# A change to a kernel

A Trainium2 kernel in raw Bass. Each change is traced through the code before it is run; then its result is given, and at the end why.

## The inputs

From the reference program:

~~~python
kernel_name = 'mk_adj_resnorm_d2_adj_r2_271b53'
~~~

The reference program's inputs, by name, type and shape:

~~~text
x: float32 [8, 1024, 128]
adj: float32 [1024, 1024]
L0_gnn_others_weight: float32 [128, 128]
L0_gnn_self_weight: float32 [128, 128]
L0_gnn_att_weight: float32 [256, 1]
L1_gnn_w3_w: float32 [128, 256]
L1_gnn_w3_b: float32 [128]
L1_gnn_u3_w: float32 [128, 128]
L1_gnn_u3_b: float32 [128]
L1_gnn_w4_w: float32 [128, 256]
L1_gnn_w4_b: float32 [128]
L1_gnn_w5_w: float32 [128, 256]
L1_gnn_w5_b: float32 [128]
L1_gnn_u5_w: float32 [128, 128]
L1_gnn_u5_b: float32 [128]
~~~

## The kernel

This version passes the check below. Parts that the changes do not touch are left out, as marked.

~~~python
from contextlib import ExitStack
from concourse import mybir
F32 = mybir.dt.float32
F32R = mybir.dt.float32r
ALU = mybir.AluOpType
ACT = mybir.ActivationFunctionType
AX_X = mybir.AxisListType.X
P = 128
NEG_BIG = -9000000000000000.0
ALPHA = 0.1
EPS = 1e-5
STEPS = 5
def two_layers(nc, x, adj, others_w, self_w, att_w, w3, w3_b, u3, u3_b, w4, w4_b, w5, w5_b, u5, u5_b, out):
    B, N, D = x.shape
    assert D == P and N % (2 * P) == 0 and B % 2 == 0
    NT = N // P
    HT = NT // 2
    H = N // 2
    assert H * 4 == 2048
    PAIRS = B // 2
    with ExitStack() as top:
        def psum(name):
            return top.enter_context(nc.psum_tensor(name, [P, H], F32))
        def sem(name):
            return top.enter_context(nc.semaphore(name))
        def sb(name, shape, dt=F32, ctx=top):
            return ctx.enter_context(nc.sbuf_tensor(name, shape, dt))
        bank = [psum(f"bank{i}") for i in range(8)]
        adjT = sb("adjT", [P, NT, N], F32R)
        x1 = sb("x1", [P, B, NT, D])
        ident = sb("ident", [P, P])
        minus_half = sb("minus_half", [P, NT])
        bias_in = sb("bias_in", [P, 5])
        bias = sb("bias", [P, 3])
# ... lines 35 to 37 left out
        with ExitStack() as l0:
            def sb0(name, shape, dt=F32):
                return sb(name, shape, dt, l0)
# ... lines 41 to 48 stand in the diff
            empty = sb0("empty", [P, NT])
            w_in = sb0("w_in", [P, 3, 2 * D])
            u_in = sb0("u_in", [P, 2, D])
# ... lines 52 to 55 left out
            att = sb0("att", [P, 2])
            att_rep = sb0("att_rep", [P, D])
            wa = sb0("wa", [P, 2])
# ... lines 59 to 68 stand in the diff
            nmx = sb0("nmx", [P, NT])
            wexp = sb0("wexp", [P, NT])
            dw = sb0("dw", [P, NT])
# ... lines 72 to 77 left out
            yT = sb0("yT", [P, N])
# ... lines 79 to 81 left out
            yc = sb0("yc", [P, NT, D])
            ysq = sb0("ysq", [P, NT, D])
            yvar = sb0("yvar", [P, NT])
# ... lines 85 to 91 stand in the diff
            setup_dve = sem("setup_dve")
            setup_pe = sem("setup_pe")
            adj_turned = sem("adj_turned")
# ... lines 95 to 103 stand in the diff
            c_ready = sem("c_ready")
            v_ready = sem("v_ready")
            h_in_psum = sem("h_in_psum")
# ... lines 107 to 110 left out
            prob_used = sem("prob_used")
# ... lines 112 to 118 left out
            yT_ready = sem("yT_ready")
            y_in_psum = sem("y_in_psum")
            y_copied = sem("y_copied")
# ... lines 122 to 127 left out
            yrs_ready = sem("yrs_ready")
            x1_ready = sem("x1_ready")
            N_SMALL = 3 + 2 + 2 + 2 + 5
# ... lines 131 to 141 stand in the diff
                            sp.dma_start(x_in[:, s, :, :], x[2 * k + 2 + s].rearrange("(t p) f -> p t f", p=P))\
                              .then_inc(x_loaded[s], 16)
                @block.gpsimd
                def _(pool):
                    pool.memset(ident[:], 0.0).then_inc(const_ready, 1)
# ... lines 147 to 149 left out
                    pool.affine_select(out=ident[:], in_=ident[:], compare_op=ALU.not_equal, fill=1.0, base=0,
                                       pattern=[[-1, P]], channel_multiplier=1).then_inc(const_ready, 1)
                    def split_g(b, half):
                        t = slice(half * HT, half * HT + HT)
                        pool.wait_ge(hs_ready, 2 * b + half + 1)
                        pool.wait_ge(wexp_ready, 2 * b + half + 1)
                        pool.tensor_tensor(g[:, t, :], hs[:, t, :],
                                           wexp[:, t].unsqueeze(2).broadcast_to([P, HT, D]), ALU.mult)\
                            .then_inc(g_ready, 1)
                        pool.wait_ge(ghi_ready, 2 * b + half + 1)
                        pool.tensor_tensor(g_lo[:, t, :], g[:, t, :], g_hi[:, t, :].bitcast(F32), ALU.subtract)\
                            .then_inc(glo_ready, 1)
                    def norm(b):
                        pool.wait_ge(ymean_ready, b + 1)
                        pool.tensor_tensor(yc[:], y[:], ymean[:].unsqueeze(2).broadcast_to([P, NT, D]),
                                           ALU.subtract).then_inc(yc_ready, 1)
                        pool.wait_ge(yve_ready, b + 1)
                        pool.tensor_tensor(yrs[:], yve[:], minus_half[:], ALU.pow).then_inc(yrs_ready, 1)
                        pool.wait_ge(yrs_ready, b + 1)
                        pool.tensor_tensor(x1[:, b, :, :], yc[:], yrs[:].unsqueeze(2).broadcast_to([P, NT, D]),
                                           ALU.mult).then_inc(x1_ready, 1)
# ... lines 171 to 180 stand in the diff
                    for i, w in enumerate((w3, w4, w5)):
                        act.dma_start(w_in[:, i, :], w).then_inc(small_loaded, 16)
# ... lines 183 to 185 left out
                    act.dma_start(ws[:], self_w).then_inc(small_loaded, 16)
                    for i in range(2):
# ... lines 188 to 206 stand in the diff
                            if not first:
                                act.wait_ge(prob_used, 2 * b + half - 1)
                            for q in range(HT):
                                jt = half * HT + q
                                act.activation(prob[:, jt, :], logit[:, q, :], ACT.Exp, bias=nmx[:, jt:jt + 1],
                                               accum_out=ssum[:, jt:jt + 1]).then_inc(prob_ready, 1)
                            act.wait_ge(dw_ready, 2 * b + half + 1)
                            act.activation(wexp[:, half * HT:half * HT + HT], dw[:, half * HT:half * HT + HT],
                                           ACT.Exp).then_inc(wexp_ready, 1)
                    def round_g(b):
                        for half in range(2):
                            t = slice(half * HT, half * HT + HT)
                            act.wait_ge(g_ready, 2 * b + half + 1)
                            act.activation(g_hi[:, t, :], g[:, t, :], ACT.Identity).then_inc(ghi_ready, 1)
                    def copy_y(b):
# ... lines 222 to 243 stand in the diff
                    square(B - 2)
                    copy_y(B - 1)
                    square(B - 1)
                @block.vector
                def _(dve):
# ... lines 249 to 252 left out
                    dve.tensor_tensor(gates[:, W34, :], left[:, 0, :], right[:, 0, :], ALU.add)
                    dve.tensor_tensor(gates[:, W4, :], left[:, 1, :], right[:, 1, :], ALU.add)
                    dve.tensor_tensor(gates[:, W5, :], left[:, 2, :], right[:, 2, :], ALU.add).then_inc(setup_dve, 1)
                    dve.wait_ge(setup_dve, 1)
                    dve.tensor_tensor(gates[:, W34, :], gates[:, W34, :], gates[:, W4, :], ALU.subtract)
                    dve.tensor_tensor(bias[:, 0:2], bias_in[:, 0:2], bias_in[:, 3:4].broadcast_to([P, 2]), ALU.add)
                    dve.tensor_tensor(bias[:, 2:3], bias_in[:, 2:3], bias_in[:, 4:5], ALU.add)
                    dve.wait_ge(const_ready, 4)
                    dve.tensor_tensor(ysum[:, 0:1], att[:, 0:1], att[:, 1:2], ALU.add).then_inc(setup_dve, 1)
                    dve.wait_ge(setup_dve, 2)
                    dve.tensor_scalar(att_rep[:], att_rep[:], ysum[:, 0:1], None, ALU.mult).then_inc(setup_dve, 1)
                    dve.wait_ge(setup_pe, 1)
                    dve.tensor_copy(woT[:], bank[4][:, 0:D]).then_inc(setup_dve, 1)
                    dve.wait_ge(setup_pe, 2)
                    dve.tensor_copy(gate_hi[:, 0:4, :].rearrange("p a d -> p (a d)"), bank[5][:]).then_inc(setup_dve, 1)
                    dve.tensor_copy(gate_hi[:, 4, :], bank[6][:, 0:D]).then_inc(setup_dve, 1)
                    dve.wait_ge(setup_dve, 6)
                    dve.tensor_tensor(gate_lo[:, 0:4, :].rearrange("p a d -> p (a d)"), bank[5][:],
                                      gate_hi[:, 0:4, :].rearrange("p a d -> p (a d)").bitcast(F32), ALU.subtract)
                    dve.tensor_tensor(gate_lo[:, 4, :], bank[6][:, 0:D], gate_hi[:, 4, :].bitcast(F32), ALU.subtract)
# ... lines 273 to 340 stand in the diff
                            t = slice(half * HT, half * HT + HT)
                            dve.wait_ge(wexp_ready, 2 * b + half + 1)
                            dve.tensor_tensor(rs[:, t], wexp[:, t], deg[:, t], ALU.mult).then_inc(s_step, 1)
                            dve.wait_ge(s_step, 6 * b + 3 * half + 1)
                            dve.tensor_tensor(rs[:, t], rs[:, t], ssum[:, t], ALU.add).then_inc(s_step, 1)
                            dve.wait_ge(s_step, 6 * b + 3 * half + 2)
                            dve.reciprocal(rs[:, t], rs[:, t]).then_inc(s_step, 1)
                            dve.wait_ge(s_step, 6 * b + 3 * half + 3)
                            dve.wait_ge(h_in_psum, 2 * b + half + 1)
# ... lines 350 to 390 stand in the diff
                    pe.wait_ge(setup_dve, 3)
                    pe.transpose(bank[4][:, 0:D], wo[:], ident[:]).then_inc(setup_pe, 1)
                    for a in range(4):
                        pe.transpose(bank[5][:, a * D:(a + 1) * D], gates[:, a, :], ident[:])
                    pe.transpose(bank[6][:, 0:D], gates[:, 4, :], ident[:]).then_inc(setup_pe, 1)
# ... lines 396 to 426 stand in the diff
                            i = pe.matmul(bT[0][:, q:q + 1], xT[:, s, at + 1:at + 2 * P:2], wa[:, 1:2],
                                          start=False, stop=True)
                        i.then_inc(c_in_psum, 1)
                    def project(b, s, first=False):
                        for half in range(2):
                            if not first:
                                pe.wait_ge(hs_ready, 2 * b + half - 1)
                            for q in range(HT):
                                at = (half * HT + q) * P
# ... lines 436 to 444 stand in the diff
                            if jt % HT == 0:
                                pe.wait_ge(hs_ready, 2 * b + jt // HT + 1)
                            i = pe.matmul(bO[0][:], hs[:, jt, :], prob[:, jt, :], start=False, stop=(jt == NT - 1))
                            if jt % HT == HT - 1:
                                i.then_inc(prob_used, 1)
                        for jt in range(NT):
                            if jt % HT == 0:
                                pe.wait_ge(glo_ready, 2 * b + jt // HT + 1)
                            pe.matmul(bO[1][:], g_hi[:, jt, :], mask[:, jt, :], start=False, stop=False)
                            i = pe.matmul(bO[1][:], g_lo[:, jt, :], mask[:, jt, :], start=False, stop=(jt == NT - 1))
                        i.then_inc(o_in_psum, 1)
                    def turn_back(b):
                        for half in range(2):
# ... lines 458 to 483 stand in the diff
        with ExitStack() as l1:
            def sb1(name, shape, dt=F32):
                return sb(name, shape, dt, l1)
            hN_hi = [sb1(f"hN_hi_{s}", [P, NT, D], F32R) for s in "AB"]
            hN_lo = [sb1(f"hN_lo_{s}", [P, NT, D], F32R) for s in "AB"]
            hT = [sb1(f"hT_{s}", [P, N]) for s in "AB"]
            hT_hi = [sb1(f"hT_hi_{s}", [P, N], F32R) for s in "AB"]
            hT_lo = [sb1(f"hT_lo_{s}", [P, N], F32R) for s in "AB"]
            m_hi = [sb1(f"m_hi_{u}", [P, H], F32R) for u in UNITS]
            m_lo = [sb1(f"m_lo_{u}", [P, H], F32R) for u in UNITS]
            r = [sb1(f"r_{u}", [P, H]) for u in UNITS]
            z = [sb1(f"z_{u}", [P, H]) for u in UNITS]
            cand = [sb1(f"cand_{u}", [P, H]) for u in UNITS]
            rh_hi = [sb1(f"rh_hi_{u}", [P, H], F32R) for u in UNITS]
            rh_lo = [sb1(f"rh_lo_{u}", [P, H], F32R) for u in UNITS]
# ... lines 499 to 504 stand in the diff
                return [sem(f"{name}_{'AB'[u // 2]}{u % 2}") for u in UNITS]
            m_done = per_unit("m_done")
# ... lines 507 to 542 left out
            def half_cols(u):
                return slice((u % 2) * H, (u % 2) * H + H)
            def half_tiles(u):
                return slice((u % 2) * HT, (u % 2) * HT + HT)
            def flat(ap):
                return ap.rearrange("p t d -> p (t d)")
            def rounds(eng, body, close):
                with eng.Fori(0, PAIRS - 1) as pair:
                    with eng.Fori(1, STEPS) as step:
                        body(pair * STEPS + step, pair * (STEPS - 1) + step)
                    close(pair, pair * STEPS + STEPS, True)
                with eng.Fori(1, STEPS) as step:
                    body(step + (PAIRS - 1) * STEPS, step + (PAIRS - 1) * (STEPS - 1))
                close(PAIRS - 1, PAIRS * STEPS, False)
            with nc.Block() as block:
                @block.sync
                def _(sp):
                    def store(pair):
                        for u in (2, 3, 0, 1):
                            sp.wait_ge(normal, count(u, pair))
                            sp.dma_start(out[2 * pair + u // 2].rearrange("(t p) f -> p t f", p=P)[:, half_tiles(u), :],
                                         y[u][:]).then_inc(stored, 16)
                    sp.sem_inc(y_free, 1)
                    with sp.Fori(0, PAIRS) as pair:
                        store(pair)
                        sp.wait_ge(stored, 4 * 16 * pair + 4 * 16)
                        sp.sem_inc(y_free, 1)
                    sp.wait_ge(stored, 4 * 16 * PAIRS)
                @block.gpsimd
                def _(pool):
                    def split_hT(u, n):
# ... lines 574 to 576 left out
                        pool.tensor_scalar(hT_hi[s][:, c], hT[s][:, c], 1.0, 1.0, ALU.mult, ALU.mult).then_inc(hT_hi_done[u], 1)
# ... lines 578 to 580 left out
                    def centre(u, pair):
                        pool.wait_ge(mean_done, count(u, pair))
                        pool.tensor_tensor(y[u][:], y[u][:], stat[:, u, MEAN, :].unsqueeze(2).broadcast_to([P, HT, D]),
                                           ALU.subtract).then_inc(centred, 1)
                    def normalise(u, pair):
# ... lines 586 to 589 left out
                        pool.tensor_tensor(y[u][:], y[u][:], stat[:, u, RS, :].unsqueeze(2).broadcast_to([P, HT, D]),
                                           ALU.mult).then_inc(normal, 1)
# ... lines 592 to 608 left out
                def _(act):
                    def round_m(u, n):
                        act.wait_ge(m_done[u], n)
                        act.activation(m_hi[u][:], bM[u % 2][:], ACT.Identity).then_inc(m_hi_done[u], 1)
                    def reset_gate(u, n):
                        act.wait_ge(r_in_psum[u], n)
                        act.activation(r[u][:], bG[u % 2][:], ACT.Sigmoid, bias=bias[:, 1:2]).then_inc(r_done[u], 1)
                    def update_gate(u, n):
                        act.wait_ge(z_in_psum[u], n)
                        act.activation(z[u][:], bG[u % 2][:], ACT.Sigmoid, bias=bias[:, 0:1]).then_inc(z_done[u], 1)
                    def candidate(u, n):
                        act.wait_ge(cand_in_psum[u], n)
                        act.activation(cand[u][:], bC[u % 2][:], ACT.Tanh, bias=bias[:, 2:3]).then_inc(cand_done[u], 1)
                    def round_h(u, turns):
                        act.wait_ge(turned[u], turns)
                        act.activation(flat(hN_hi[u // 2][:, half_tiles(u), :]), bX[u % 2][:], ACT.Identity)\
                           .then_inc(hN_hi_done[u], 1)
                    def start(u, b, pair, replaces=True):
                        act.activation(hN_hi[u // 2][:, half_tiles(u), :], x1[:, b, half_tiles(u), :], ACT.Identity)\
# ... lines 628 to 631 left out
                        act.activation(hT[u // 2][:, half_cols(u)], bX[u % 2][:], ACT.Identity).then_inc(h_done[u], 1)
                    def square(u, pair):
                        act.wait_ge(centred, count(u, pair))
                        act.activation(ysq[u % 2][:], y[u][:], ACT.Square).then_inc(squared, 1)
# ... lines 636 to 658 left out
                    def close(pair, n, more):
# ... lines 660 to 668 left out
                        square(2, pair)
                        square(3, pair)
                        if more:
                            round_m(2, n + 1)
                            start(0, 2 * pair + 2, pair + 1)
                            start(1, 2 * pair + 2, pair + 1)
# ... lines 675 to 680 stand in the diff
                    round_m(3, 1)
                    rounds(act, body, close)
                @block.vector
                def _(dve):
                    def rest_of_m(u, n):
                        dve.wait_ge(m_hi_done[u], n)
                        dve.tensor_tensor(m_lo[u][:], bM[u % 2][:], m_hi[u][:].bitcast(F32), ALU.subtract)\
                           .then_inc(m_lo_done[u], 1)
                    def reset_h(u, n):
                        dve.wait_ge(r_done[u], n)
                        dve.tensor_tensor(r[u][:], r[u][:], hT[u // 2][:, half_cols(u)], ALU.mult).then_inc(rh_done[u], 1)
# ... lines 692 to 694 left out
                        dve.tensor_tensor(rh_lo[u][:], r[u][:], rh_hi[u][:].bitcast(F32), ALU.subtract)\
                           .then_inc(rh_lo_done[u], 1)
                    def new_h(u, n, final=False):
                        h = hT[u // 2][:, half_cols(u)]
                        dve.wait_ge(cand_done[u], n)
                        dve.tensor_tensor(cand[u][:], cand[u][:], h, ALU.subtract).then_inc(diff_done[u], 1)
                        dve.wait_ge(diff_done[u], n)
                        dve.tensor_tensor(cand[u][:], cand[u][:], z[u][:], ALU.mult).then_inc(zdiff_done[u], 1)
                        dve.wait_ge(zdiff_done[u], n)
                        if final:
                            dve.tensor_tensor(cand[u][:], cand[u][:], h, ALU.add).then_inc(last_h, 1)
                        else:
                            dve.tensor_tensor(h, cand[u][:], h, ALU.add).then_inc(h_done[u], 1)
                    def rest_of_h(u, n):
                        dve.wait_ge(hN_hi_done[u], n + 1)
                        t = half_tiles(u)
                        dve.tensor_tensor(flat(hN_lo[u // 2][:, t, :]), bX[u % 2][:],
                                          flat(hN_hi[u // 2][:, t, :]).bitcast(F32), ALU.subtract)\
                           .then_inc(hN_lo_done[u], 1)
                    def start(u, b, n):
# ... lines 715 to 717 left out
                        dve.tensor_tensor(hN_lo[u // 2][:, t, :], x1[:, b, t, :], hN_hi[u // 2][:, t, :].bitcast(F32),
                                          ALU.subtract).then_inc(hN_lo_done[u], 1)
                    def residual(u, b, pair):
                        dve.wait_ge(last_turned, count(u, pair))
                        dve.wait_ge(y_free, pair + 1)
                        dve.tensor_tensor(y[u][:], bX[u % 2][:].rearrange("p (t d) -> p t d", d=D),
                                          x1[:, b, half_tiles(u), :], ALU.add).then_inc(y_done, 1)
                    def mean(u, pair):
                        dve.wait_ge(y_done, count(u, pair))
                        dve.tensor_reduce(stat[:, u, SUM, :], y[u][:], AX_X, ALU.add).then_inc(sum_done, 1)
                        dve.wait_ge(sum_done, count(u, pair))
                        dve.tensor_scalar(stat[:, u, MEAN, :], stat[:, u, SUM, :], 1.0 / D, None, ALU.mult)\
                           .then_inc(mean_done, 1)
                    def variance(u, pair):
                        dve.wait_ge(squared, count(u, pair))
                        dve.tensor_reduce(stat[:, u, SQ, :], ysq[u % 2][:], AX_X, ALU.add).then_inc(sq_done, 1)
                        dve.wait_ge(sq_done, count(u, pair))
                        dve.tensor_scalar(stat[:, u, VE, :], stat[:, u, SQ, :], 1.0 / D, EPS, ALU.mult, ALU.add)\
                           .then_inc(ve_done, 1)
# ... lines 737 to 791 left out
                def _(pe):
                    def adjacency(u, n, k0, k1):
                        s, dst = u // 2, bM[u % 2][:]
                        for k in range(k0, k1):
                            part, jt = (hN_hi, k) if k < NT else (hN_lo, k - NT)
                            if jt % HT == 0 and u % 2 == 0:
                                done = hN_hi_done if k < NT else hN_lo_done
                                pe.wait_ge(done[2 * s + jt // HT], n)
# ... lines 800 to 919 left out
~~~

## The check

Each version is built for the chip and then run in the instruction-level simulator with its race detector on. The run must end, and the outputs must be finite and agree with the reference within bounds. A version can fail by a data race, a semaphore race, a deadlock, NaN or inf, wrong values, a read of memory that it has not written, or a refusal by the build. The simulator fills memory that was never written with NaN and refuses most reads of bytes that still belong to an earlier tile.

## Change 1, to the kernel above

~~~diff
--- before.py
+++ after.py
@@ -41,8 +41,8 @@
             adj_in = x1[:, 0:NT // 2 * 2, :, :].rearrange("p b t d -> p (b t d)")\
                 .rearrange("p (t n) -> p t n", n=N)
             neg = sb0("neg", [P, NT, H])
-            mask_raw = sb0("mask_raw", [P, 2, H])
             mask = sb0("mask", [P, NT, H], F32R)
+            part = sb0("part", [P, NT, NT])
             deg = sb0("deg", [P, NT])
             neg_max = sb0("neg_max", [P, NT])
             hi_neg = sb0("hi_neg", [P, NT])
@@ -59,10 +59,11 @@
             wa_rep = sb0("wa_rep", [P, D])
             x_in = sb0("x_in", [P, 2, NT, D])
             xT = sb0("xT", [P, 2, N])
-            s_row = sb0("s_row", [P, 2, H])
+            s_row = sb0("s_row", [P, N])
             v_row = sb0("v_row", [P, 2, 2, H])
             c_raw = sb0("c_raw", [P, HT])
-            c_col = sb0("c_col", [P, 2, 2, HT])
+            c_lr = sb0("c_lr", [P, 2, HT])
+            c_col = sb0("c_col", [P, NT])
             logit = sb0("logit", [P, 4, H])
             prob = sb0("prob", [P, NT, H])
             mx = sb0("mx", [P, NT])
@@ -85,7 +86,7 @@
             yve = sb0("yve", [P, NT])
             yrs = sb0("yrs", [P, NT])
             bT, bH, bV, bO = bank[0:2], bank[2:4], bank[4:6], bank[6:8]
-            adj_loaded = sem("adj_loaded")
+            adj_loaded = [sem(f"adj_loaded_{i}") for i in range(NT)]
             small_loaded = sem("small_loaded")
             x_loaded = [sem("x_loaded_even"), sem("x_loaded_odd")]
             const_ready = sem("const_ready")
@@ -95,9 +96,10 @@
             adjT_copied = sem("adjT_copied")
             masks_made = sem("masks_made")
             masks_done = sem("masks_done")
+            masks_reduced = sem("masks_reduced")
             xT_in_psum = sem("xT_in_psum")
-            xT_copied = [sem("xT_copied_0"), sem("xT_copied_1")]
-            v_in_psum = sem("v_in_psum")
+            xT_copied = sem("xT_copied")
+            s_in_psum = sem("s_in_psum")
             s_copied = sem("s_copied")
             c_in_psum = sem("c_in_psum")
             c_step = sem("c_step")
@@ -131,11 +133,11 @@
             with nc.Block() as block:
                 @block.sync
                 def _(sp):
-                    for q in range(NT):
-                        sp.dma_start(adj_in[:, q, :], adj[q * P:(q + 1) * P, :]).then_inc(adj_loaded, 16)
                     for s in range(2):
                         sp.dma_start(x_in[:, s, :, :], x[s].rearrange("(t p) f -> p t f", p=P))\
                           .then_inc(x_loaded[s], 16)
+                    for q in range(NT):
+                        sp.dma_start(adj_in[:, q, :], adj[q * P:(q + 1) * P, :]).then_inc(adj_loaded[q], 16)
                     with sp.Fori(0, PAIRS - 1) as k:
                         for s in range(2):
                             sp.wait_ge(xT_in_psum, 4 * k + 2 * s + 2)
@@ -171,10 +173,10 @@
                         pool.wait_ge(x1_ready, b + 1)
                     split_g(0, 0)
                     split_g(0, 1)
-                    with pool.Fori(1, B) as b:
-                        split_g(b, 0)
-                        split_g(b, 1)
-                        norm(b - 1)
+                    with pool.Fori(0, B - 1) as b:
+                        split_g(b + 1, 0)
+                        split_g(b + 1, 1)
+                        norm(b)
                     norm(B - 1)
                 @block.scalar
                 def _(act):
@@ -188,19 +190,19 @@
                         act.dma_start(att[:, i:i + 1], att_w[i * D:(i + 1) * D, :]).then_inc(small_loaded, 16)
                     for i, w in enumerate((w3_b, w4_b, w5_b, u3_b, u5_b)):
                         act.dma_start(bias_in[:, i:i + 1], w.rearrange("(p a) -> p a", a=1)).then_inc(small_loaded, 16)
-                    for n in range(2 * NT):
-                        jt, half = n // 2, n % 2
-                        act.wait_ge(adj_turned, n + 1)
-                        act.activation(adjT[:, jt, half * H:(half + 1) * H], bank[n % 4][:], ACT.Identity)\
-                           .then_inc(adjT_copied, 1)
-                    def prepare(b, s, first=False):
-                        act.wait_ge(xT_in_psum, 2 * b + 1)
-                        if not first:
-                            act.wait_ge(yT_ready, 2 * b - 3)
-                        act.activation(xT[:, s, 0:H], bT[0][:], ACT.Identity).then_inc(xT_copied[0], 1)
-                        for t in range(2):
-                            act.wait_ge(v_in_psum, 2 * b + t + 1)
-                            act.activation(s_row[:, t, :], bV[t][:], ACT.Identity).then_inc(s_copied, 1)
+                    act.sem_inc(y_copied, 2)
+                    def copy_x(b, s, first=False):
+                        for half in range(2):
+                            act.wait_ge(xT_in_psum, 2 * b + half + 1)
+                            if not first:
+                                act.wait_ge(yT_ready, 2 * b + half - 3)
+                            act.activation(xT[:, s, half * H:half * H + H], bT[half][:], ACT.Identity)\
+                               .then_inc(xT_copied, 1)
+                    def copy_rows(b):
+                        for half in range(2):
+                            act.wait_ge(s_in_psum, 2 * b + half + 1)
+                            act.activation(s_row[:, half * H:half * H + H], bV[half][:], ACT.Identity)\
+                               .then_inc(s_copied, 1)
                     def exponentials(b, first=False):
                         for half in range(2):
                             act.wait_ge(nmx_ready, 2 * b + half + 1)
@@ -222,22 +224,32 @@
                         for half in range(2):
                             act.wait_ge(y_in_psum, 2 * b + half + 1)
                             act.activation(y[:, half * HT:half * HT + HT, :].rearrange("p t d -> p (t d)"),
-                                           bT[half][:], ACT.Identity).then_inc(y_copied, 1)
+                                           bO[half][:], ACT.Identity).then_inc(y_copied, 1)
                     def square(b):
                         act.wait_ge(yc_ready, b + 1)
                         act.activation(ysq[:], yc[:], ACT.Square).then_inc(ysq_ready, 1)
-                    prepare(0, 0, first=True)
+                    for b in range(2):
+                        copy_x(b, b, first=True)
+                        if b:
+                            act.wait_ge(v_ready, 2)
+                        copy_rows(b)
+                    for n in range(2 * NT):
+                        it, half = n // 2, n % 2
+                        act.wait_ge(adj_turned, n + 1)
+                        act.activation(adjT[:, half * HT:half * HT + HT, it * P:(it + 1) * P],
+                                       bO[half][:].rearrange("p (t i) -> p t i", i=P), ACT.Identity)\
+                           .then_inc(adjT_copied, 1)
                     exponentials(0, first=True)
-                    prepare(1, 1, first=True)
                     round_g(0)
                     with act.Fori(0, PAIRS - 1) as k:
                         for s in range(2):
-                            b = 2 * k + 1 + s
-                            exponentials(b)
-                            prepare(b + 1, s)
-                            copy_y(b - 1)
-                            round_g(b)
-                            square(b - 1)
+                            b = 2 * k + s
+                            exponentials(b + 1)
+                            copy_x(b + 2, s)
+                            copy_y(b)
+                            copy_rows(b + 2)
+                            round_g(b + 1)
+                            square(b)
                     exponentials(B - 1)
                     copy_y(B - 2)
                     round_g(B - 1)
@@ -273,68 +285,34 @@
                     dve.wait_ge(setup_pe, 3)
                     dve.tensor_copy(wa[:], bank[7][:, 0:2])
                     dve.tensor_copy(wa_rep[:], bank[7][:, D:2 * D]).then_inc(setup_dve, 1)
-                    for n in range(2 * NT):
-                        jt, half = n // 2, n % 2
-                        dve.wait_ge(adjT_copied, n + 1)
-                        src = adjT[:, jt, half * H:(half + 1) * H].bitcast(F32)
-                        if half == 0:
-                            dve.tensor_scalar(neg[:, jt, :], src, 0.0, NEG_BIG, ALU.is_le, ALU.mult)\
-                               .then_inc(masks_made, 1)
-                            dve.wait_ge(masks_made, n + 1)
-                            dve.tensor_reduce(neg_max[:, jt:jt + 1], neg[:, jt, :], AX_X, ALU.max)
-                        else:
-                            dve.tensor_scalar(mask_raw[:, jt % 2, :], src, 0.0, None, ALU.is_gt)\
-                               .then_inc(masks_made, 1)
-                            dve.wait_ge(masks_made, n + 1)
-                            dve.tensor_reduce(deg[:, jt:jt + 1], mask_raw[:, jt % 2, :], AX_X, ALU.add)\
-                               .then_inc(masks_done, 1)
-                            dve.wait_ge(masks_done, 4 * jt + 1)
-                            dve.tensor_scalar(hi_neg[:, jt:jt + 1], deg[:, jt:jt + 1], 0.0, NEG_BIG,
-                                              ALU.is_le, ALU.mult).then_inc(masks_done, 1)
-                            dve.wait_ge(masks_done, 4 * jt + 2)
-                            dve.tensor_tensor(empty[:, jt:jt + 1], hi_neg[:, jt:jt + 1], neg_max[:, jt:jt + 1],
-                                              ALU.max).then_inc(masks_done, 1)
-                            dve.wait_ge(masks_done, 4 * jt + 3)
-                            dve.tensor_scalar(empty[:, jt:jt + 1], empty[:, jt:jt + 1], 0.0, None, ALU.is_lt)\
-                               .then_inc(masks_done, 1)
-                            dve.wait_ge(masks_done, 4 * jt + 4)
-                            dve.tensor_scalar(mask[:, jt, :], mask_raw[:, jt % 2, :], empty[:, jt:jt + 1], None,
-                                              ALU.max)
-                            dve.scalar_tensor_tensor(out=deg[:, jt:jt + 1], in0=empty[:, jt:jt + 1],
-                                                     scalar=float(H), in1=deg[:, jt:jt + 1],
-                                                     op0=ALU.mult, op1=ALU.max)
-                    def prepare(b, s):
-                        dve.wait_ge(xT_in_psum, 2 * b + 2)
-                        dve.tensor_copy(xT[:, s, H:N], bT[1][:]).then_inc(xT_copied[1], 1)
+                    def rows(b, s):
+                        dve.wait_ge(s_copied, 2 * b + 2)
                         for t in range(2):
-                            dve.wait_ge(s_copied, 2 * b + t + 1)
-                            dve.scalar_tensor_tensor(out=v_row[:, s, t, :], in0=s_row[:, t, :], scalar=ALPHA,
-                                                     in1=s_row[:, t, :], op0=ALU.mult, op1=ALU.max)\
+                            dve.scalar_tensor_tensor(out=v_row[:, s, t, :], in0=s_row[:, t:N:2], scalar=ALPHA,
+                                                     in1=s_row[:, t:N:2], op0=ALU.mult, op1=ALU.max)\
                                .then_inc(v_ready, 1)
                         dve.wait_ge(c_in_psum, b + 1)
                         dve.tensor_copy(c_raw[:], bT[0][:, 0:HT]).then_inc(c_step, 1)
                         dve.wait_ge(c_step, 2 * b + 1)
-                        dve.scalar_tensor_tensor(out=c_raw[:], in0=c_raw[:], scalar=ALPHA, in1=c_raw[:],
+                        dve.scalar_tensor_tensor(out=c_lr[:, s, :], in0=c_raw[:], scalar=ALPHA, in1=c_raw[:],
                                                  op0=ALU.mult, op1=ALU.max).then_inc(c_step, 1)
                         dve.wait_ge(c_step, 2 * b + 2)
-                        for t in range(2):
-                            dve.tensor_tensor(c_col[:, s, t, :], c_raw[:], hi_neg[:, t * HT:(t + 1) * HT], ALU.add)\
-                               .then_inc(c_ready, 1)
                     def logits(b, s, half, first=False):
                         t = slice(half * HT, half * HT + HT)
+                        dve.wait_ge(c_step, 2 * b + 2)
+                        dve.tensor_tensor(c_col[:, t], c_lr[:, s, :], hi_neg[:, t], ALU.add).then_inc(c_ready, 1)
                         dve.wait_ge(c_ready, 2 * b + half + 1)
-                        dve.wait_ge(v_ready, 2 * b + half + 1)
                         for q in range(HT):
                             jt = half * HT + q
                             if not first:
                                 dve.wait_ge(prob_ready, NT * b + HT * half + q - HT + 1)
                                 dve.nop(nofuse=True)
                             dve.tensor_tensor_reduce(logit[:, q, :], v_row[:, s, half, :], neg[:, jt, :],
-                                                     1.0, c_col[:, s, half, q:q + 1], ALU.add, ALU.max,
+                                                     1.0, c_col[:, jt:jt + 1], ALU.add, ALU.max,
                                                      mx[:, jt:jt + 1]).then_inc(logit_ready, 1)
                         dve.wait_ge(logit_ready, NT * b + HT * half + HT)
                         dve.tensor_scalar(nmx[:, t], mx[:, t], -1.0, None, ALU.mult).then_inc(nmx_ready, 1)
-                        dve.tensor_tensor(dw[:, t], c_col[:, s, half, :], mx[:, t], ALU.subtract)\
+                        dve.tensor_tensor(dw[:, t], c_col[:, t], mx[:, t], ALU.subtract)\
                            .then_inc(dw_ready, 1)
                     def scale(b):
                         for half in range(2):
@@ -350,41 +328,82 @@
                             dve.tensor_tensor(hs[:, t, :], bH[half][:].rearrange("p (t d) -> p t d", d=D),
                                               rs[:, t].unsqueeze(2).broadcast_to([P, HT, D]), ALU.mult)\
                                .then_inc(hs_ready, 1)
-                    def residual(b, s):
-                        for half in range(2):
-                            c = slice(half * H, half * H + H)
+                    def residual(b, s, half):
+                        c = slice(half * H, half * H + H)
+                        if half == 0:
+                            dve.wait_ge(prob_used, 2 * b + 2)
+                        else:
                             dve.wait_ge(o_in_psum, b + 1)
-                            dve.tensor_tensor(yT[:, c], bO[half][:], xT[:, s, c], ALU.add).then_inc(yT_ready, 1)
-                    def norm(b):
-                        dve.wait_ge(y_copied, 2 * b + 2)
+                        dve.tensor_tensor(yT[:, c], bO[half][:], xT[:, s, c], ALU.add).then_inc(yT_ready, 1)
+                    def mean(b):
+                        dve.wait_ge(y_copied, 2 * b + 4)
                         dve.tensor_reduce(ysum[:], y[:], AX_X, ALU.add).then_inc(ysum_ready, 1)
                         dve.wait_ge(ysum_ready, b + 1)
                         dve.tensor_scalar(ymean[:], ysum[:], 1.0 / D, None, ALU.mult).then_inc(ymean_ready, 1)
+                    def variance(b):
                         dve.wait_ge(ysq_ready, b + 1)
                         dve.tensor_reduce(yvar[:], ysq[:], AX_X, ALU.add).then_inc(yvar_ready, 1)
                         dve.wait_ge(yvar_ready, b + 1)
                         dve.tensor_scalar(yve[:], yvar[:], 1.0 / D, EPS, ALU.mult, ALU.add).then_inc(yve_ready, 1)
-                    prepare(0, 0)
+                    rows(0, 0)
+                    rows(1, 1)
+                    for n in range(2 * NT):
+                        it, half = n // 2, n % 2
+                        t = slice(half * HT, half * HT + HT)
+                        dve.wait_ge(adjT_copied, n + 1)
+                        src = adjT[:, t, it * P:(it + 1) * P].bitcast(F32)
+                        if it < HT:
+                            block_ = neg[:, t, it * P:(it + 1) * P]
+                            dve.tensor_scalar(block_, src, 0.0, NEG_BIG, ALU.is_le, ALU.mult).then_inc(masks_made, 1)
+                            dve.wait_ge(masks_made, n + 1)
+                            dve.tensor_reduce(part[:, it, t], block_, AX_X, ALU.max).then_inc(masks_reduced, 1)
+                        else:
+                            block_ = mask[:, t, (it - HT) * P:(it - HT + 1) * P]
+                            dve.tensor_scalar(block_, src, 0.0, None, ALU.is_gt).then_inc(masks_made, 1)
+                            dve.wait_ge(masks_made, n + 1)
+                            dve.tensor_reduce(part[:, it, t], block_.bitcast(F32), AX_X, ALU.add)\
+                               .then_inc(masks_reduced, 1)
+                    dve.wait_ge(masks_reduced, 2 * NT)
+                    dve.tensor_reduce(neg_max[:], part[:, 0:HT, :].rearrange("p i j -> p j i"), AX_X, ALU.max)
+                    dve.tensor_reduce(deg[:], part[:, HT:NT, :].rearrange("p i j -> p j i"), AX_X, ALU.add)\
+                       .then_inc(masks_done, 1)
+                    dve.wait_ge(masks_done, 1)
+                    dve.tensor_scalar(hi_neg[:], deg[:], 0.0, NEG_BIG, ALU.is_le, ALU.mult).then_inc(masks_done, 1)
+                    dve.wait_ge(masks_done, 2)
+                    dve.tensor_tensor(empty[:], hi_neg[:], neg_max[:], ALU.max).then_inc(masks_done, 1)
+                    dve.wait_ge(masks_done, 3)
+                    dve.tensor_scalar(empty[:], empty[:], 0.0, None, ALU.is_lt).then_inc(masks_done, 1)
+                    dve.wait_ge(masks_done, 4)
+                    dve.scalar_tensor_tensor(out=deg[:], in0=empty[:], scalar=float(H), in1=deg[:],
+                                             op0=ALU.mult, op1=ALU.max)
                     logits(0, 0, 0, first=True)
                     logits(0, 0, 1)
-                    prepare(1, 1)
+                    for jt in range(NT):
+                        dve.tensor_scalar(mask[:, jt, :], mask[:, jt, :].bitcast(F32), empty[:, jt:jt + 1], None,
+                                          ALU.max)
                     scale(0)
                     with dve.Fori(0, PAIRS - 1) as k:
                         for s in range(2):
-                            b = 2 * k + 1 + s
-                            logits(b, 1 - s, 0)
-                            residual(b - 1, s)
-                            logits(b, 1 - s, 1)
-                            prepare(b + 1, s)
-                            scale(b)
-                            norm(b - 1)
+                            b = 2 * k + s
+                            logits(b + 1, 1 - s, 0)
+                            logits(b + 1, 1 - s, 1)
+                            residual(b, s, 0)
+                            residual(b, s, 1)
+                            scale(b + 1)
+                            mean(b)
+                            rows(b + 2, s)
+                            variance(b)
                     logits(B - 1, 1, 0)
-                    residual(B - 2, 0)
                     logits(B - 1, 1, 1)
+                    residual(B - 2, 0, 0)
+                    residual(B - 2, 0, 1)
                     scale(B - 1)
-                    norm(B - 2)
-                    residual(B - 1, 1)
-                    norm(B - 1)
+                    mean(B - 2)
+                    variance(B - 2)
+                    residual(B - 1, 1, 0)
+                    residual(B - 1, 1, 1)
+                    mean(B - 1)
+                    variance(B - 1)
                 @block.tensor
                 def _(pe):
                     pe.wait_ge(const_ready, 4)
@@ -396,31 +415,22 @@
                     pe.wait_ge(setup_dve, 4)
                     pe.matmul(bank[7][:, 0:2], woT[:], att[:], start=True, stop=True)
                     pe.matmul(bank[7][:, D:2 * D], woT[:], att_rep[:], start=True, stop=True).then_inc(setup_pe, 1)
-                    pe.wait_ge(adj_loaded, 16 * NT)
-                    for n in range(2 * NT):
-                        jt, half = n // 2, n % 2
-                        if n >= 4:
-                            pe.wait_ge(adjT_copied, n - 3)
-                        for q in range(HT):
-                            i = pe.transpose(bank[n % 4][:, q * P:(q + 1) * P],
-                                             adj_in[:, half * HT + q, jt * P:(jt + 1) * P], ident[:])
-                        i.then_inc(adj_turned, 1)
-                    pe.wait_ge(adjT_copied, 2 * NT)
                     pe.wait_ge(setup_dve, 7)
-                    def prepare(b, s, first=False):
-                        for half in range(2):
-                            if half == 0:
-                                pe.wait_ge(x_loaded[s], 8 * (b - s) + 16)
+                    def turn_x(b, s, first=False):
+                        pe.wait_ge(x_loaded[s], 8 * (b - s) + 16)
+                        if not first:
+                            pe.wait_ge(c_step, 2 * b - 1)
+                        for half in range(2):
                             for q in range(HT):
                                 i = pe.transpose(bT[half][:, q * P:(q + 1) * P], x_in[:, s, half * HT + q, :], ident[:])
                             i.then_inc(xT_in_psum, 1)
-                        for half in range(2):
-                            pe.wait_ge(xT_copied[half], b + 1)
-                        if not first:
-                            pe.wait_ge(s_copied, 2 * b)
-                        for t in range(2):
-                            pe.matmul(bV[t][:], wa_rep[:], xT[:, s, t:N:2], start=True, stop=True)\
-                              .then_inc(v_in_psum, 1)
+                    def rows(b, s, first=False):
+                        for half in range(2):
+                            pe.wait_ge(xT_copied, 2 * b + half + 1)
+                            if half == 0 and not first:
+                                pe.wait_ge(s_copied, 2 * b)
+                            pe.matmul(bV[half][:], wa_rep[:], xT[:, s, half * H:half * H + H], start=True, stop=True)\
+                              .then_inc(s_in_psum, 1)
                         for q in range(HT):
                             at = 2 * P * q
                             pe.matmul(bT[0][:, q:q + 1], xT[:, s, at:at + 2 * P:2], wa[:, 0:1], start=True, stop=False)
@@ -436,9 +446,8 @@
                                 i = pe.matmul(bH[half][:, q * D:(q + 1) * D], xT[:, s, at:at + P], wo[:],
                                               start=True, stop=True)
                             i.then_inc(h_in_psum, 1)
-                    def attend(b, s, first=False):
-                        if not first:
-                            pe.wait_ge(yT_ready, 2 * b)
+                    def attend(b, s):
+                        pe.wait_ge(y_copied, 2 * b + 2)
                         for half in range(2):
                             pe.matmul(bO[half][:], ws[:], xT[:, s, half * H:half * H + H], start=True, stop=False)
                         for jt in range(NT):
@@ -458,26 +467,35 @@
                             pe.wait_ge(yT_ready, 2 * b + half + 1)
                             for q in range(HT):
                                 at = (half * HT + q) * P
-                                i = pe.transpose(bT[half][:, q * P:(q + 1) * P], yT[:, at:at + P], ident[:])
+                                i = pe.transpose(bO[half][:, q * P:(q + 1) * P], yT[:, at:at + P], ident[:])
                             i.then_inc(y_in_psum, 1)
-                    prepare(0, 0, first=True)
+                    for b in range(2):
+                        turn_x(b, b, first=(b == 0))
+                        rows(b, b, first=(b == 0))
                     project(0, 0, first=True)
-                    pe.wait_ge(c_step, 1)
-                    prepare(1, 1)
-                    attend(0, 0, first=True)
-                    project(1, 1)
+                    for n in range(2 * NT):
+                        it, half = n // 2, n % 2
+                        if half == 0:
+                            pe.wait_ge(adj_loaded[it], 16)
+                        if n >= 2:
+                            pe.wait_ge(adjT_copied, n - 1)
+                        for q in range(HT):
+                            at = (half * HT + q) * P
+                            i = pe.transpose(bO[half][:, q * P:(q + 1) * P], adj_in[:, it, at:at + P], ident[:])
+                        i.then_inc(adj_turned, 1)
+                    pe.wait_ge(adjT_copied, 2 * NT)
                     with pe.Fori(0, PAIRS - 1) as k:
                         for s in range(2):
-                            b = 2 * k + 1 + s
-                            pe.wait_ge(c_step, 2 * b + 1)
-                            prepare(b + 1, s)
-                            pe.wait_ge(c_step, 2 * b + 3)
-                            turn_back(b - 1)
-                            attend(b, 1 - s)
-                            project(b + 1, s)
+                            b = 2 * k + s
+                            project(b + 1, 1 - s)
+                            attend(b, s)
+                            turn_x(b + 2, s)
+                            turn_back(b)
+                            rows(b + 2, s)
+                    project(B - 1, 1)
+                    attend(B - 2, 0)
                     turn_back(B - 2)
                     attend(B - 1, 1)
-                    pe.wait_ge(y_copied, 2 * B - 2)
                     turn_back(B - 1)
         A, Bs = 0, 1
         UNITS = range(4)
@@ -499,6 +517,7 @@
             y = [sb1(f"y_{u}", [P, HT, D]) for u in UNITS]
             ysq = [sb1(f"ysq_{i}", [P, HT, D]) for i in range(2)]
             stat = sb1("stat", [P, 4, 5, HT])
+            table_in = sb1("table_in", [P, 1])
             SUM, MEAN, SQ, VE, RS = range(5)
             bM, bG, bC, bX = bank[0:2], bank[2:4], bank[4:6], bank[6:8]
             def per_unit(name):
@@ -675,6 +694,7 @@
                             round_m(3, n + 1)
                         square(0, pair)
                         square(1, pair)
+                    act.activation(table_in[:], bias[:, 0:1], ACT.Sigmoid)
                     for u in (2, 3, 0, 1):
                         start(u, u // 2, 0, replaces=False)
                     round_m(2, 1)
~~~

### Trace

1. Hunks in order.
 - Buffers: `mask_raw` goes. `part` [P,8,8] and `c_lr` [P,2,4] arrive, `s_row` becomes [P,1024] and `c_col` [P,8].
 - Semaphores: `adj_loaded` becomes eight, `masks_reduced` is new, `xT_copied` becomes one, and `v_in_psum` becomes `s_in_psum`.
 - SP: x loads come before adj loads.
 - Pool: the loop is re-indexed to 0..B-2.
 - ACT: `y_copied` starts at 2. `prepare` splits into `copy_x` and `copy_rows`, the adjT copies read `bO`, and `copy_y` reads `bO`.
 - DVE: `rows`, block-wise masks, `c_col` built inside `logits`, `residual` per half, and `mean`/`variance` split.
 - PE: `turn_x`, `rows`, adjacency turned by row block into banks 6 and 7, `turn_back` into `bO`.
 - Layer 1: `table_in` plus one Sigmoid.

2. Sizes: H=512, N=1024, NT=8, HT=4. Layer 0 loses 4096 bytes for `mask_raw` and gains 256+32-32, so it shrinks. Layer 1 grows by 4 bytes before padding. Semaphores rise by 7; the full list is left out, but the 256 on the core that the Trainium skill's overview gives, of which some are reserved, leave room for the printed names.

3. PE start. `turn_x(0,0)` waits `x_loaded[0]>=16` and fills banks 0 and 1. ACT copies at `xT_in_psum` 1 and 2. `rows(0)` waits `xT_copied` 1 and 2, writes banks 4 and 5, then c into bank 0. Banks 4 to 7 held setup results; `pe.wait_ge(setup_dve, 7)` stands first, and the DVE reads of banks 5 to 7 precede increment 7 on its FIFO. `turn_x(1,1)` waits `c_step>=1`, the copy of bank 0 by `rows(0,0)`. Bank 1 was freed when `xT_copied>=2` was met.

4. Is single `s_row` overwritten early? For b=1, ACT waits `v_ready>=2`. In the loop, `copy_rows(b+2)` follows `exponentials(b+1)`, which waits for `nmx_ready` of b+1; DVE emits that after `rows(b+1)`. The read is over. The values agree too: `s_row[:, t:N:2]` selects the same 512 columns that `xT[:, s, t:N:2]` gave.

5. The removed `v_ready` wait in `logits`: v_row is written on DVE before the second `c_step` increment of the same batch. `dve.wait_ge(c_step, 2 * b + 2)` therefore covers it, since the Trainium skill's VectorE page asks for a semaphore on same-engine read-after-write and its PSUM page states the queue is strict FIFO. `c_lr` is covered by the same wait, and `c_col` by `c_ready>=2b+half+1`, one increment per half in order.

6. Adjacency. n=0: it=0, bank 6, `adj_loaded[0]>=16`. n=2 waits `adjT_copied>=1`, bank 6 read. n=15 waits 14, which covers n=13 in bank 7. Each bank holds [j, i] for four j blocks; the copy puts it in `adjT[:, half*4:+4, it*128:+128]`, so adjT[p,jt,i]=adj[i,jt*128+p], as before. ACT's strided output is in SBUF, legal.

7. Masks. it 0..3 writes all 512 columns of `neg`, it 4..7 all of `mask`; `part[:, it, t]` gets every entry. Masks wait `masks_made>=n+1` before each reduce, then `masks_reduced>=16`. `neg_max` has no increment but precedes the `deg` reduce that raises `masks_done` to 1. hi_neg, empty and deg use waits 2, 3, 4. Counting reads the raw 0/1 mask, and the in-place `ALU.max` with `empty` comes later, after `masks_done>=4`. Does PE see the repaired mask? It waits for `glo_ready`, which follows `hs_ready` from `scale(0)`, behind the repair in DVE's queue. `neg` is done before `logits(0,0,0)`.

8. `y_copied`: `act.sem_inc(y_copied, 2)`, then `copy_y(b)` brings it to 2b+4. `attend(0)` waits 2, free at once, and the banks are clear by `adjT_copied>=16`. `attend(1)` waits 4, after `copy_y(0)`. `attend(B-1)` waits 2B, reached by `copy_y(B-2)`. `mean(b)` waits 2b+4. All increments come from ACT in program order, so no different set meets a wait.

9. Bank 6/7 reuse inside one batch. `residual(b,0)` waits `prob_used>=2b+2`; both increments sit on bank 6 matmuls and the last is the final write there. PE may then be writing bank 7 only. `turn_back` waits `yT_ready>=2b+half+1` before writing the bank that DVE read. The bank rule of the Trainium skill's PSUM page is kept in both directions.

10. xT slot reuse: `copy_x(b+2)` half 0 waits `yT_ready>=2b+1`. PE's reads of xT by project and attend precede the `prob_used` count that residual needs. Half 1 waits 2b+2, after `o_in_psum`. yT itself: `residual(b,0)` needs `attend(b)`, which follows `turn_back(b-1)` on PE.

11. A middle trip b for a cycle:
 - PE `project(b+1)` needs `hs_ready` 2b+1 and 2b+2, given by last trip's `scale(b)`.
 - `attend(b)` needs prob and g of b, from the last trip.
 - `turn_x(b+2)` needs `c_step>=2b+3`; `rows(b+1)` left 2b+4. `x_loaded` must be 16k+32, reached by load k.
 - ACT `exponentials(b+1)` and DVE `logits(b+1)` alternate halves and need only `prob_used` from attend(b).
 - DVE residuals let `copy_x` and `turn_back` proceed, then `scale(b+1)`.
 - `copy_y(b)` releases `mean(b)`. PE `rows(b+2)`, ACT `copy_rows(b+2)`, DVE `rows(b+2)`, `round_g(b+1)`, Pool `norm(b)`, `square(b)` and `variance(b)` follow in turn.
 No back edge appears.

12. Other write-after-read pairs. hs: `scale(b+1)` follows both residuals of b, and `o_in_psum` implies Pool finished too. g_hi and g_lo follow `hs_ready` of b+1. wexp: ACT passed `round_g(b)` and then `dw_ready`. y: `copy_y(b+1)` follows `square(b)`, which waited `yc_ready`. ymean, yve and ysq are ordered through that same chain. x1 aliases adj_in, but `norm(0)` comes after every turn.

13. Last trips: the loop ends at b=B-3, and the tail runs project(B-1), attend(B-2), turn_back(B-2), attend(B-1), turn_back(B-1). The DVE tail residuals and means meet these in the same order; Pool does split_g(B-1), norm(B-2), norm(B-1). `square(B-2)` before `copy_y(B-1)` keeps y. Counts close.

14. `table_in` reads `bias[:, 0:1]`, written in layer 0, and nobody reads the result.

15. Forecast: no fault stands. The riskiest access is `residual(b, s, 0)` reading bank 6 while PE still accumulates in bank 7, closed by `dve.wait_ge(prob_used, 2 * b + 2)`; next is the turned-back y in the same banks, closed by `pe.wait_ge(y_copied, 2 * b + 2)`. Remaining doubt lies with left-out lines and builder checks. A pass is expected.

Verdict before the run: it passes the check (chance of passing: 86 in 100).

### Result

The version passed the check.

## Why change 1 passed

A near version failed with a data race:

~~~text
RaceCondition: Single-core race (core 0)
WRITE(c_raw) without proper synchronization with prior op READ(c_raw) which is DVE instruction #21, but this WRITE is only synchronized with DVE instructions through #20.
Prior Instruction I-429 : DVE TensorScalarPtr wait:S[c_step]>=1 out=[dt.float32@c_lr_set:[[8, 128], [1, 4]]] in=[dt.float32@c_raw_set:[[4, 128], [1, 4]], 0.1, dt.float32@c_raw_set:[[4, 128], [1, 4]]] op0=AluOpType.mult reverse0=False op1=AluOpType.max reverse1=False apply_transpose=False is_tensor_scalar_addr=False is_scalar_tensor_tensor=True is_tensor_tensor_scan=False negate_second_output=False  update:S[c_step]++1
[cut]
~~~

From that version to this one:

~~~diff
--- before.py
+++ after.py
@@ -297,4 +297,5 @@
                         dve.scalar_tensor_tensor(out=c_lr[:, s, :], in0=c_raw[:], scalar=ALPHA, in1=c_raw[:],
                                                  op0=ALU.mult, op1=ALU.max).then_inc(c_step, 1)
+                        dve.wait_ge(c_step, 2 * b + 2)
                     def logits(b, s, half, first=False):
                         t = slice(half * HT, half * HT + HT)
~~~

The change calls `rows(0, 0)` and `rows(1, 1)` back to back, and both use the single `c_raw`. The second call's `dve.tensor_copy(c_raw[:], bT[0][:, 0:HT])` must come after the first call's `scalar_tensor_tensor` has read `c_raw`.

The only line that keeps that order is the closing `dve.wait_ge(c_step, 2 * b + 2)` in `rows`, which is `c_step` >= 2 for b=0. The near version lacks exactly that line. Its message names `READ(c_raw)` by DVE instruction #21, I-429, writing `c_lr`, and a WRITE synchronised only through #20. #20 is likely the first copy. The other waits on the way prove no more: `s_copied` and `c_in_psum` come from ACT and PE, and `turn_x(1, 1)` needs only `c_step` >= 1.

Inside the loop, `logits(b + 1, ...)` waits `c_step` >= 2b+4 before `rows(b + 2, s)`, so only the opening pair depends on the line. In the earlier kernel the same wait stood in `prepare`, and the two `logits(0, ...)` calls, with their `c_ready` waits, stood between the two `prepare` calls.

The deciding rule, that program order on DVE does not itself order this write after the read, comes from the message. The Trainium skill's PSUM page calls the VectorE queue strict FIFO, so harm on a chip from the missing wait is unclear and not run.

The trace in hindsight. The forecast was right. The deciding pair was missed, though. Step 5 weighs `c_step` only for `v_row` and `c_lr`, and quotes the wait in `logits`. Step 12 lists write-after-read pairs without `c_raw`. Step 15 names banks 6 and 7 as the riskiest place. The recounted numbers hold: seven more semaphores, `c_step` >= 2b+3, `x_loaded` 16k+32, `y_copied` 2b+4 and a last loop batch of B-3. Step 14, "nobody reads the result", rests on left-out lines, as does the semaphore total in step 2. The pass settles the doubts of step 15 about left-out lines and builder checks for the simulator, not for a chip.

To carry over. When a change places two calls of a DVE helper back to back and they share a scratch buffer such as `c_raw`, check that a wait covers the first call's last read before the second call's first write. A wait on the write that preceded that read is not enough for the race detector.
